# A change to a kernel

A Trainium2 kernel in raw Bass. Each change is traced through the code before it is run; then its result is given, and at the end why.

## The inputs

From the reference program:

~~~python
kernel_name = 'mk_adaln_ffn_d1_seqx_r4_237bf5'
_drawn_inputs = setup_inputs
def setup_inputs(seed: int=0):
    np.random.seed(seed)
    _w = jnp.asarray
    def _rec_inputs():
        import jax
        import jax.numpy as jnp
        _rk = jax.random.key(seed)
        x = -7.109e-05 + 0.9999 * jax.random.normal(jax.random.fold_in(_rk, 1), (128, 64, 1024), jnp.float32)
        _lenS = 64 - jax.random.randint(jax.random.fold_in(_rk, 7), (128,), 0, max(1, 64 // 4) + 1, jnp.int32)
        _lenS2 = 64 - jax.random.randint(jax.random.fold_in(_rk, 8), (128,), 0, max(1, 64 // 4) + 1, jnp.int32)
        itok_B_0_15 = jax.random.randint(jax.random.fold_in(_rk, 11), (128,), 0, 16, jnp.int32)
        return (x, itok_B_0_15)
    x, itok_B_0_15 = _rec_inputs()
    def _L0_cond_setup():
        import jax, jax.numpy as jnp
        import numpy as np
        B, C, T = (64, 64, 1024)
        S, D = (16, 64)
        key = jax.random.key(seed)
        k1, k2, k3 = jax.random.split(key, 3)
        x = jax.random.normal(k1, (B, C, T), dtype=jnp.float32)
        condition = jax.random.randint(k2, (B,), 0, S, dtype=jnp.int64)
        bound = float(np.sqrt(6.0 / C))
        weights = jax.random.uniform(k3, (S, C, D), dtype=jnp.float32, minval=-bound, maxval=bound)
        return {'x': x, 'condition': condition, 'weights': weights}
    _L0_cond_all = _L0_cond_setup()
    _L0_cond_in = {k: v for k, v in _L0_cond_all.items() if k in ('weights',)}
    del _L0_cond_all
    def _L0_ffn_setup():
        import jax, jax.numpy as jnp
        import numpy as np
        B, S, IN, OUT = (4, 512, 1024, 1024)
        key = jax.random.key(seed)
        k_x, k_w, k_s, k_b = jax.random.split(key, 4)
        x = jax.random.normal(k_x, (B, S, IN), dtype=jnp.float16)
        w_q = jax.random.randint(k_w, (IN, OUT), -128, 128, dtype=jnp.int32).astype(jnp.int8)
        scale = (jax.random.uniform(k_s, (OUT,), dtype=jnp.float32) * 0.02 + 0.001).astype(jnp.float16)
        bias = jax.random.normal(k_b, (OUT,), dtype=jnp.float16)
        return {'x': x, 'w_q': w_q, 'scale': scale, 'bias': bias}
    _L0_ffn_all = _L0_ffn_setup()
    _L0_ffn_in = {k: v for k, v in _L0_ffn_all.items() if k in ('w_q', 'scale', 'bias')}
    del _L0_ffn_all
    return {'x': x, 'itok_B_0_15': itok_B_0_15, 'L0_cond_weights': _L0_cond_in['weights'], 'L0_ffn_w_q': _L0_ffn_in['w_q'], 'L0_ffn_scale': _L0_ffn_in['scale'], 'L0_ffn_bias': _L0_ffn_in['bias']}
def setup_inputs(seed=0):
    import zlib
    import numpy as np
    out = dict(_drawn_inputs(seed))
    spreads = {}
    factors = {}
    for name, (base, spread) in spreads.items():
        noise = np.random.default_rng([zlib.crc32(name.encode()), seed]).standard_normal(out[name].shape)
        drawn = base * np.exp(spread * noise) if base else spread * noise
        out[name] = jnp.asarray(drawn.astype(out[name].dtype))
    for name, factor in factors.items():
        out[name] = (out[name] * factor).astype(out[name].dtype)
    return out
~~~

## The kernel

This version passes the check below.

~~~python
import concourse.bass as bass
from concourse import mybir
from contextlib import ExitStack
def cond_ffn_residual(
    nc: bass.Bass,
    x: bass.AP,
    cond: bass.AP,
    cond_w: bass.AP,
    w_q_words: bass.AP,
    scale: bass.AP,
    bias: bass.AP,
    out: bass.AP,
):
    fp32 = mybir.dt.float32
    fp32r = mybir.dt.float32r
    fp16 = mybir.dt.float16
    int8 = mybir.dt.int8
    int32 = mybir.dt.int32
    ALU = mybir.AluOpType
    ACT = mybir.ActivationFunctionType
    P = 128
    Q = 32
    NQ = P // Q
    B, C, T = x.shape
    _, S, D = cond_w.shape
    O = bias.shape[0]
    BP = P // C
    PAIRS = B // BP
    KT = T // P
    TQ = T // NQ
    NH = 512
    HALVES = O // NH
    SLOTS = 4
    ROUNDS = PAIRS // SLOTS
    TWO = 2
    GP = HALVES * BP
    DMA = 16
    WARM = 17
    WQ_BLOCKS = [(0, 2), (2, KT)]
    WQ_BLOCK_OF = [n for n, (lo, hi) in enumerate(WQ_BLOCKS) for _ in range(lo, hi)]
    LAST = PAIRS - 1
    KH = KT // 2
    x_pairs = x.rearrange("(n b) c t -> n (b c) t", b=BP)
    out_pairs = out.rearrange("(n b) d o -> n (b d) o", b=BP)
    wq_tiles = w_q_words.rearrange("(g k t) o -> g t k o", g=NQ, t=Q)
    def rows(b):
        return slice(b * C, (b + 1) * C)
    def cols(h):
        return slice(h * NH, (h + 1) * NH)
    def exists(pair):
        return 0 <= pair < PAIRS if isinstance(pair, int) else True
    def at_least(eng, semaphore, value):
        if not isinstance(value, int) or value > 0:
            eng.wait_ge(semaphore, value)
    ctx = ExitStack()
    with ctx:
        def sb(name, shape, dt):
            return ctx.enter_context(nc.sbuf_tensor(name, shape, dt))
        def pb(name, shape, dt):
            return ctx.enter_context(nc.psum_tensor(name, shape, dt))
        def sem(name):
            return ctx.enter_context(nc.semaphore(name))
        cond_sb = sb("cond_sb", [1, B], int32)
        table = sb("table", [P, S, D], fp32)
        parts = sb("parts", [P, S, 3 * D], fp32r)
        wq_words = sb("wq_words", [P, KT, O // 4], int32)
        wq_sb = wq_words[:, :, :].bitcast(int8)
        w16 = sb("w16", [P, KT, O], fp16)
        w = sb("w", [P, KT, O], fp32r)
        scale_bc = sb("scale_bc", [P, O], fp16)
        bias_bc = sb("bias_bc", [P, O], fp16)
        table_load = sb("table_load", [P, 1], fp32)
        idle = sb("idle", [P, NH], fp16)
        idle_r = sb("idle_r", [P, NH], fp32r)
        xq = [sb(f"xq{s}", [P, NQ, TQ], fp32) for s in range(SLOTS)]
        xt = [sb(f"xt{s}", [P, KT, P], fp32) for s in range(TWO)]
        xt_hi = [sb(f"xt_hi{s}", [P, KT, P], fp32r) for s in range(TWO)]
        xt_lo = [sb(f"xt_lo{s}", [P, KT, P], fp32r) for s in range(TWO)]
        gg = [[sb(f"gg{s}_{b}", [P, O], fp32r) for b in range(BP)] for s in range(TWO)]
        cw = [[sb(f"cw{s}_{b}", [P, 2 * D], fp32r) for b in range(BP)] for s in range(TWO)]
        low = sb("low", [P, O], fp32)
        both = [sb(f"both{s}", [P, O], fp32) for s in range(TWO)]
        res = [sb(f"res{s}", [P, O], fp32) for s in range(SLOTS)]
        g_ps = [[pb(f"g_ps{s}_{h}", [P, NH], fp32) for h in range(HALVES)] for s in range(TWO)]
        o_ps = [pb(f"o_ps{b}", [P, O], fp32) for b in range(BP)]
        s_cond = sem("cond_loaded")
        s_table = sem("table_loaded")
        s_scale = sem("scale_loaded")
        s_bias = sem("bias_loaded")
        s_wq = [sem(f"wq_loaded{n}") for n in range(len(WQ_BLOCKS))]
        s_w16 = sem("w16_ready")
        s_w = sem("w_ready")
        s_idle = sem("idle_zeroed")
        s_thi = sem("table_high_ready")
        s_tlo = sem("table_low_ready")
        s_xq = [sem(f"xq_loaded{s}") for s in range(SLOTS)]
        s_x = [sem(f"x_loaded{s}") for s in range(SLOTS)]
        s_first = {n: sem(f"first_pair_{n}") for n in ("xt", "xt_hi", "xt_lo")}
        s_xt = sem("xt_ready")
        s_xthi = sem("xt_hi_ready")
        s_xtlo = sem("xt_lo_ready")
        s_g = sem("g_half_done")
        s_ghi = sem("g_hi_ready")
        s_glo = sem("g_lo_ready")
        s_cw = sem("cw_ready")
        s_o = sem("o_batch_done")
        s_low = sem("low_ready")
        s_both = sem("both_ready")
        s_xb = sem("x_plus_bias_ready")
        s_res = sem("result_ready")
        s_last_o = sem("last_pair_o_done")
        s_last_sum = sem("last_pair_sum_ready")
        s_last_res = sem("last_pair_half_ready")
        s_last_out = sem("last_pair_half_stored")
        s_out = [sem(f"out_stored{s}") for s in range(SLOTS)]
        block = ctx.enter_context(nc.Block())
        def rounds(eng, period, extra):
            def one(r):
                for s in range(SLOTS):
                    period(r * SLOTS + s, s, r)
            one(0)
            with eng.Fori(1, ROUNDS - 1) as r:
                one(r)
            one(ROUNDS - 1)
            for s in range(extra):
                period(PAIRS + s, s, ROUNDS)
        @block.sync
        def _(sp):
            def pair_of(ap, pair):
                return ap[pair, :, :] if isinstance(pair, int) else (
                    ap[bass.ds(pair, 1), :, :].rearrange("a p t -> (a p) t"))
            def load_quarters(pair, s):
                for g in range(NQ):
                    sp.dma_start(xq[s][g * Q:(g + 1) * Q, :, :],
                                 pair_of(x_pairs, pair)[:, g * TQ:(g + 1) * TQ].rearrange("(q c) t -> c q t", q=NQ)
                                 ).then_inc(s_xq[s], DMA)
            def load_x(pair, s):
                sp.dma_start(res[s][:, :], pair_of(x_pairs, pair)).then_inc(s_x[s], DMA)
            def load_wq(n):
                lo, hi = WQ_BLOCKS[n]
                for g in range(NQ):
                    sp.dma_start(wq_words[g * Q:(g + 1) * Q, lo:hi, :], wq_tiles[g, :, lo:hi, :]
                                 ).then_inc(s_wq[n], DMA)
            sp.dma_start(scale_bc[:, :], scale.rearrange("(a o) -> a o", a=1).to_broadcast([P, O])
                         ).then_inc(s_scale, DMA)
            load_wq(0)
            load_wq(1)
            load_quarters(1, 1)
            load_quarters(2, 2)
            sp.dma_start(cond_sb[:, :], cond.rearrange("(a b) -> a b", a=1)).then_inc(s_cond, DMA)
            sp.dma_start(bias_bc[:, :], bias.rearrange("(a o) -> a o", a=1).to_broadcast([P, O])
                         ).then_inc(s_bias, DMA)
            load_x(0, 0)
            load_quarters(3, 3)
            def period(pair, s, r):
                if exists(pair + SLOTS):
                    sp.wait_ge(s_xt, pair + 1)
                    load_quarters(pair + SLOTS, s)
                if exists(pair + 1):
                    t = (s + 1) % SLOTS
                    at_least(sp, s_out[t], DMA * (r + (s + 1) // SLOTS))
                    load_x(pair + 1, t)
                if isinstance(pair, int) and pair - 2 == LAST:
                    sp.wait_ge(s_res, PAIRS)
                    sp.dma_start(out_pairs[LAST, :, cols(0)], res[LAST % SLOTS][:, cols(0)]).then_inc(s_last_out, DMA)
                    sp.wait_ge(s_last_res, BP)
                    sp.dma_start(out_pairs[LAST, :, cols(1)], res[LAST % SLOTS][:, cols(1)]).then_inc(s_last_out, DMA)
                elif exists(pair - 2):
                    t = (s - 2) % SLOTS
                    sp.wait_ge(s_res, pair - 1)
                    sp.dma_start(pair_of(out_pairs, pair - 2), res[t][:, :]).then_inc(s_out[t], DMA)
            rounds(sp, period, 2)
            for s in range(SLOTS):
                sp.wait_ge(s_out[s], DMA * (ROUNDS - (s == LAST % SLOTS)))
            sp.wait_ge(s_last_out, DMA * HALVES)
        @block.gpsimd
        def _(pool):
            def take_low(pair, two):
                pool.wait_ge(s_xt, pair + 1)
                pool.wait_ge(s_xthi, pair + 1)
                nc.gpsimd.tensor_tensor(xt_lo[two][:, :, :], xt[two][:, :, :], xt_hi[two][:, :, :].bitcast(fp32),
                                        ALU.subtract).then_inc(s_xtlo, 1)
            def period(pair, s, r):
                if exists(pair - 2):
                    t = (s - 2) % SLOTS
                    pool.wait_ge(s_xb, pair - 1)
                    pool.wait_ge(s_both, BP * (pair - 1))
                    c = cols(0) if isinstance(pair, int) and pair - 2 == LAST else slice(0, O)
                    nc.gpsimd.tensor_tensor(res[t][:, c], res[t][:, c], both[s % TWO][:, c], ALU.add
                                            ).then_inc(s_res, 1)
                if exists(pair + 1) and not (isinstance(pair, int) and pair == 0):
                    at_least(pool, s_g, HALVES * pair)
                    take_low(pair + 1, (s + 1) % TWO)
                if exists(pair):
                    if isinstance(pair, int) and pair == 0:
                        pool.wait_ge(s_w16, KT)
                        pool.wait_ge(s_bias, DMA)
                    pool.wait_ge(s_x[s], DMA * (r + 1))
                    nc.gpsimd.tensor_tensor(res[s][:, :], res[s][:, :], bias_bc[:, :], ALU.add
                                            ).then_inc(s_xb, 1)
            rounds(pool, period, 2)
        @block.scalar
        def _(act):
            def take_high(pair, two):
                act.wait_ge(s_xt, pair + 1)
                nc.scalar.activation(xt_hi[two][:, :, :], xt[two][:, :, :], ACT.Copy).then_inc(s_xthi, 1)
            def pick(pair, two):
                for b in range(BP):
                    c = act.value_load(cond_sb[0:1, bass.ds(pair * BP + b, 1)], min_val=0, max_val=S - 1)
                    nc.scalar.activation(cw[two][b][:, :],
                                         parts[:, bass.ds(c, 1), b * D:(b + 2) * D].bitcast(fp32)
                                         .rearrange("p a d -> p (a d)"), ACT.Copy).then_inc(s_cw, 1)
            def g_high(pair, two, h):
                act.wait_ge(s_g, HALVES * pair + h + 1)
                for b in range(BP):
                    nc.scalar.activation(gg[two][b][rows(b), cols(h)], g_ps[two][h][rows(b), :], ACT.Copy
                                         ).then_inc(s_ghi, 1)
            def widen(k):
                act.wait_ge(s_w16, k + 1)
                nc.scalar.activation(w[:, k, :], w16[:, k, :], ACT.Copy).then_inc(s_w, 1)
            def first_high(h):
                ks = slice(h * KH, (h + 1) * KH)
                act.wait_ge(s_xt if h else s_first["xt"], 1)
                nc.scalar.activation(xt_hi[0][:, ks, :], xt[0][:, ks, :], ACT.Copy
                                     ).then_inc(s_xthi if h else s_first["xt_hi"], 1)
            def table_high(at):
                nc.scalar.activation(parts[:, :, at:at + D], table[:, :, :], ACT.Copy).then_inc(s_thi, 1)
            for g in range(NQ):
                act.dma_start(xq[0][g * Q:(g + 1) * Q, :, :],
                              x_pairs[0, :, g * TQ:(g + 1) * TQ].rearrange("(q c) t -> c q t", q=NQ)
                              ).then_inc(s_xq[0], DMA)
            for b in range(BP):
                act.dma_start(table[rows(b), :, :], cond_w).then_inc(s_table, DMA)
            act.wait_ge(s_idle, 1)
            nc.scalar.activation(table_load[:, :], idle[:, 0:1], ACT.Copy)
            first_high(0)
            widen(0)
            first_high(1)
            widen(1)
            take_high(1, 1)
            widen(2)
            act.wait_ge(s_table, BP * DMA)
            table_high(0)
            for k in range(3, KT):
                widen(k)
            table_high(2 * D)
            def period(pair, s, r):
                if isinstance(pair, int) and pair == 0:
                    act.wait_ge(s_g, HALVES)
                    take_high(2, 0)
                    g_high(0, 0, 0)
                    g_high(0, 0, 1)
                    act.wait_ge(s_thi, 2)
                    act.wait_ge(s_tlo, 1)
                    act.wait_ge(s_cond, DMA)
                    pick(0, 0)
                    return
                if exists(pair - 1) and not (isinstance(pair, int) and pair == 1):
                    g_high(pair - 1, (s - 1) % TWO, 1)
                if exists(pair + 1) and not (isinstance(pair, int) and pair == 1):
                    at_least(act, s_g, HALVES * pair)
                    take_high(pair + 1, (s + 1) % TWO)
                if exists(pair):
                    at_least(act, s_o, BP * (pair - 1))
                    g_high(pair, s % TWO, 0)
                    pick(pair, s % TWO)
                if isinstance(pair, int) and pair - 1 == LAST:
                    for b in range(BP):
                        act.wait_ge(s_last_o, b + 1)
                        act.wait_ge(s_both, BP * LAST)
                        nc.scalar.activation(low[rows(b), cols(0)], o_ps[b][rows(1 - b), cols(0)], ACT.Copy
                                             ).then_inc(s_low, 1)
                elif exists(pair - 1):
                    for b in range(BP):
                        act.wait_ge(s_o, BP * (pair - 1) + b + 1)
                        at_least(act, s_both, BP * (pair - 2) + b + 1)
                        nc.scalar.activation(low[rows(b), :], o_ps[b][rows(1 - b), :], ACT.Copy
                                             ).then_inc(s_low, 1)
            rounds(act, period, 1)
        @block.vector
        def _(dve):
            nc.vector.memset(idle[:, :], 0.0).then_inc(s_idle, 1)
            nc.vector.memset(idle_r[:, :].bitcast(fp32), 0.0).then_inc(s_idle, 1)
            def transpose(pair, s, r, two):
                dve.wait_ge(s_xq[s], DMA * NQ * (r + 1))
                nc.vector.transpose(xt[two][:, :, :].rearrange("p j (q c) -> p q j c", c=Q),
                                    xq[s][:, :, :].rearrange("p q (j t) -> p q j t", t=Q)).then_inc(s_xt, 1)
            def g_low(pair, two, h):
                for b in range(BP):
                    dve.wait_ge(s_ghi, GP * pair + BP * h + b + 1)
                    nc.vector.tensor_tensor(gg[two][b][rows(1 - b), cols(h)], g_ps[two][h][rows(b), :],
                                            gg[two][b][rows(b), cols(h)].bitcast(fp32), ALU.subtract
                                            ).then_inc(s_glo, 1)
            def first_turn(h):
                dve.wait_ge(s_xq[0], DMA * NQ)
                nc.vector.transpose(
                    xt[0][:, h * KH:(h + 1) * KH, :].rearrange("p j (q c) -> p q j c", c=Q),
                    xq[0][:, :, h * KH * Q:(h + 1) * KH * Q].rearrange("p q (j t) -> p q j t", t=Q)
                ).then_inc(s_xt if h else s_first["xt"], 1)
            def first_low(h):
                ks = slice(h * KH, (h + 1) * KH)
                dve.wait_ge(s_xthi if h else s_first["xt_hi"], 1)
                dve.wait_ge(s_xt if h else s_first["xt"], 1)
                nc.vector.tensor_tensor(xt_lo[0][:, ks, :], xt[0][:, ks, :], xt_hi[0][:, ks, :].bitcast(fp32),
                                        ALU.subtract).then_inc(s_xtlo if h else s_first["xt_lo"], 1)
            def scale_w(k):
                if k == 0:
                    dve.wait_ge(s_scale, DMA)
                dve.wait_ge(s_wq[WQ_BLOCK_OF[k]], DMA * NQ)
                nc.vector.tensor_tensor(w16[:, k, :], wq_sb[:, k, :], scale_bc[:, :], ALU.mult).then_inc(s_w16, 1)
            first_turn(0)
            scale_w(0)
            first_low(0)
            first_turn(1)
            scale_w(1)
            transpose(1, 1, 0, 1)
            first_low(1)
            scale_w(2)
            dve.wait_ge(s_xt, 2)
            dve.wait_ge(s_xthi, 2)
            nc.vector.tensor_tensor(xt_lo[1][:, :, :], xt[1][:, :, :], xt_hi[1][:, :, :].bitcast(fp32),
                                    ALU.subtract).then_inc(s_xtlo, 1)
            for k in range(3, KT):
                scale_w(k)
            dve.wait_ge(s_xtlo, 1)
            transpose(2, 2, 0, 0)
            dve.wait_ge(s_table, BP * DMA)
            dve.wait_ge(s_thi, 1)
            nc.vector.tensor_tensor(parts[:, :, D:2 * D], table[:, :, :], parts[:, :, 0:D].bitcast(fp32),
                                    ALU.subtract).then_inc(s_tlo, 1)
            def period(pair, s, r):
                if isinstance(pair, int) and pair == 0:
                    g_low(0, 0, 0)
                    g_low(0, 0, 1)
                    return
                if exists(pair - 1) and not (isinstance(pair, int) and pair == 1):
                    g_low(pair - 1, (s - 1) % TWO, 1)
                if exists(pair + 2):
                    dve.wait_ge(s_xtlo, pair + 1)
                    transpose(pair + 2, (s + 2) % SLOTS, r + (s + 2) // SLOTS, s % TWO)
                if exists(pair):
                    g_low(pair, s % TWO, 0)
                if isinstance(pair, int) and pair - 1 == LAST:
                    at_least(dve, s_res, pair - 2)
                    for b in range(BP):
                        dve.wait_ge(s_last_o, b + 1)
                        dve.wait_ge(s_low, BP * LAST + b + 1)
                        nc.vector.tensor_tensor(both[LAST % TWO][rows(b), cols(0)], o_ps[b][rows(b), cols(0)],
                                                low[rows(b), cols(0)], ALU.add).then_inc(s_both, 1)
                    dve.wait_ge(s_xb, PAIRS)
                    end = res[LAST % SLOTS]
                    for b in range(BP):
                        dve.wait_ge(s_last_o, BP + b + 1)
                        nc.vector.tensor_tensor(end[rows(b), cols(1)], o_ps[b][rows(b), cols(1)],
                                                end[rows(b), cols(1)], ALU.add).then_inc(s_last_sum, 1)
                    for b in range(BP):
                        dve.wait_ge(s_last_sum, b + 1)
                        nc.vector.tensor_tensor(end[rows(b), cols(1)], o_ps[b][rows(1 - b), cols(1)],
                                                end[rows(b), cols(1)], ALU.add).then_inc(s_last_res, 1)
                elif exists(pair - 1):
                    at_least(dve, s_res, pair - 2)
                    for b in range(BP):
                        dve.wait_ge(s_o, BP * (pair - 1) + b + 1)
                        dve.wait_ge(s_low, BP * (pair - 1) + b + 1)
                        nc.vector.tensor_tensor(both[(s - 1) % TWO][rows(b), :], o_ps[b][rows(b), :],
                                                low[rows(b), :], ALU.add).then_inc(s_both, 1)
            rounds(dve, period, 1)
        @block.tensor
        def _(pe):
            def product(two, h, k):
                for part in (xt_hi, xt_lo):
                    last = nc.tensor.matmul(g_ps[two][h][:, :], part[two][:, k, :], w[:, k, cols(h)],
                                            start=(k == 0 and part is xt_hi),
                                            stop=(k == KT - 1 and part is xt_lo))
                if k == KT - 1:
                    last.then_inc(s_g, 1)
            def stage2(two, h):
                for k in range(KT):
                    product(two, h, k)
            def keep_warm(tile, count, columns=P):
                for _ in range(count):
                    nc.tensor.matmul(o_ps[0][0:columns, cols(0)], tile[:, 0:columns], tile[:, :], start=True, stop=True)
            def first_blocks(pair, k):
                pe.wait_ge(s_w, k + 1)
                for h in range(HALVES):
                    product(pair, h, k)
            def opening():
                pe.wait_ge(s_first["xt_hi"], 1)
                pe.wait_ge(s_first["xt_lo"], 1)
                first_blocks(0, 0)
                keep_warm(idle, 6)
                first_blocks(0, 1)
                pe.wait_ge(s_idle, 2)
                keep_warm(idle_r, 4, 96)
                for _ in range(3):
                    keep_warm(idle, 1)
                    keep_warm(idle_r, 1)
                first_blocks(0, 2)
                pe.wait_ge(s_xthi, 2)
                pe.wait_ge(s_xtlo, 2)
                first_blocks(1, 0)
                first_blocks(1, 1)
                first_blocks(0, 3)
                first_blocks(1, 2)
                for k in range(KH, KT):
                    first_blocks(0, k)
                for k in range(KH - 1, KT):
                    first_blocks(1, k)
                stage3(0, 0)
            def stage3_half(two, b, h):
                return nc.tensor.matmul(o_ps[b][:, cols(h)], cw[two][b][:, :], gg[two][b][:, cols(h)],
                                        start=True, stop=True)
            def stage3(pair, two):
                pe.wait_ge(s_ghi, GP * (pair + 1))
                pe.wait_ge(s_glo, GP * (pair + 1))
                pe.wait_ge(s_cw, BP * (pair + 1))
                at_least(pe, s_both, BP * pair)
                for b in range(BP):
                    for h in range(HALVES):
                        last = stage3_half(two, b, h)
                    last.then_inc(s_o, 1)
            pe.wait_ge(s_idle, 1)
            keep_warm(idle, WARM)
            def period(pair, s, r):
                if isinstance(pair, int) and pair == 0:
                    opening()
                    return
                if isinstance(pair, int) and pair == 1:
                    return
                if isinstance(pair, int) and pair - 1 == LAST:
                    pe.wait_ge(s_cw, BP * PAIRS)
                    pe.wait_ge(s_both, BP * LAST)
                    for h in range(HALVES):
                        for b in range(BP):
                            pe.wait_ge(s_ghi, GP * LAST + BP * h + b + 1)
                            pe.wait_ge(s_glo, GP * LAST + BP * h + b + 1)
                            stage3_half(LAST % TWO, b, h).then_inc(s_last_o, 1)
                    return
                pe.wait_ge(s_xthi, pair + 1)
                pe.wait_ge(s_xtlo, pair + 1)
                stage2(s % TWO, 0)
                stage3(pair - 1, (s - 1) % TWO)
                stage2(s % TWO, 1)
            rounds(pe, period, 1)
_INS = ['x', 'itok_B_0_15', 'L0_cond_weights', 'L0_ffn_w_q', 'L0_ffn_scale', 'L0_ffn_bias']
_OUTS = [((128, 64, 1024), 'float32')]
def kernel(**inputs):
    import numpy as _np
    import concourse.bacc as _bacc
    from concourse import mybir as _mybir
    from concourse.bass_utils import run_bass_kernel_spmd as _run
    nc = _bacc.Bacc("TRN2", target_bir_lowering=False, num_devices=1)
    arrays, args = {}, []
    for name in _INS:
        a = _np.ascontiguousarray(inputs[name])
        if a.dtype == _np.int8:
            a = a.view(_np.int32)
        if name == 'L0_cond_weights':
            a = _np.ascontiguousarray(a.transpose(1, 0, 2))
        arrays[f"in_{name}_dram"] = a
        args.append(nc.dram_tensor(f"in_{name}_dram", a.shape, _mybir.dt.from_np(a.dtype), kind="ExternalInput").ap())
    for i, (shape, dtype) in enumerate(_OUTS):
        dt = _mybir.dt.from_np(_np.dtype(dtype))
        args.append(nc.dram_tensor(f"out_{i}_dram", shape, dt, kind="ExternalOutput").ap())
    cond_ffn_residual(nc, *args)
    r = _run(nc, [arrays], core_ids=[0])
    got = tuple(r.results[0][f"out_{i}_dram"] for i in range(len(_OUTS)))
    return got[0]
~~~

## The check

Each version is built for the chip and then run in the instruction-level simulator with its race detector on. The run must end, and the outputs must be finite and agree with the reference within bounds. A version can fail by a data race, a semaphore race, a deadlock, NaN or inf, wrong values, a read of memory that it has not written, or a refusal by the build. The simulator fills memory that was never written with NaN and refuses most reads of bytes that still belong to an earlier tile.

## Change 1, to the kernel above

~~~diff
--- before.py
+++ after.py
@@ -35,9 +35,10 @@
     TWO = 2
     GP = HALVES * BP
     DMA = 16
-    WARM = 17
-    WQ_BLOCKS = [(0, 2), (2, KT)]
+    WARM = (5, 18, 4)
+    WQ_BLOCKS = [(0, 2), (2, 4), (4, KT)]
     WQ_BLOCK_OF = [n for n, (lo, hi) in enumerate(WQ_BLOCKS) for _ in range(lo, hi)]
+    GROUPS = [0, 2, 1, 3]
     LAST = PAIRS - 1
     KH = KT // 2
     x_pairs = x.rearrange("(n b) c t -> n (b c) t", b=BP)
@@ -67,11 +68,11 @@
         wq_sb = wq_words[:, :, :].bitcast(int8)
         w16 = sb("w16", [P, KT, O], fp16)
         w = sb("w", [P, KT, O], fp32r)
-        scale_bc = sb("scale_bc", [P, O], fp16)
+        scale_rows = sb("scale_rows", [P, O], fp16)
+        one_row = sb("one_row", [P, P], fp16)
         bias_bc = sb("bias_bc", [P, O], fp16)
         table_load = sb("table_load", [P, 1], fp32)
         idle = sb("idle", [P, NH], fp16)
-        idle_r = sb("idle_r", [P, NH], fp32r)
         xq = [sb(f"xq{s}", [P, NQ, TQ], fp32) for s in range(SLOTS)]
         xt = [sb(f"xt{s}", [P, KT, P], fp32) for s in range(TWO)]
         xt_hi = [sb(f"xt_hi{s}", [P, KT, P], fp32r) for s in range(TWO)]
@@ -86,6 +87,9 @@
         s_cond = sem("cond_loaded")
         s_table = sem("table_loaded")
         s_scale = sem("scale_loaded")
+        s_scale_zero = sem("scale_rows_zeroed")
+        s_one = sem("one_row_ready")
+        s_scale_ps = sem("scale_spread")
         s_bias = sem("bias_loaded")
         s_wq = [sem(f"wq_loaded{n}") for n in range(len(WQ_BLOCKS))]
         s_w16 = sem("w16_ready")
@@ -129,29 +133,37 @@
             def pair_of(ap, pair):
                 return ap[pair, :, :] if isinstance(pair, int) else (
                     ap[bass.ds(pair, 1), :, :].rearrange("a p t -> (a p) t"))
+            def load_group(pair, s, g):
+                sp.dma_start(xq[s][g * Q:(g + 1) * Q, :, :],
+                             pair_of(x_pairs, pair)[:, g * TQ:(g + 1) * TQ].rearrange("(q c) t -> c q t", q=NQ)
+                             ).then_inc(s_xq[s], DMA)
             def load_quarters(pair, s):
-                for g in range(NQ):
-                    sp.dma_start(xq[s][g * Q:(g + 1) * Q, :, :],
-                                 pair_of(x_pairs, pair)[:, g * TQ:(g + 1) * TQ].rearrange("(q c) t -> c q t", q=NQ)
-                                 ).then_inc(s_xq[s], DMA)
+                for g in GROUPS:
+                    load_group(pair, s, g)
             def load_x(pair, s):
                 sp.dma_start(res[s][:, :], pair_of(x_pairs, pair)).then_inc(s_x[s], DMA)
-            def load_wq(n):
+            def load_wq(n, g):
                 lo, hi = WQ_BLOCKS[n]
-                for g in range(NQ):
-                    sp.dma_start(wq_words[g * Q:(g + 1) * Q, lo:hi, :], wq_tiles[g, :, lo:hi, :]
-                                 ).then_inc(s_wq[n], DMA)
-            sp.dma_start(scale_bc[:, :], scale.rearrange("(a o) -> a o", a=1).to_broadcast([P, O])
+                sp.dma_start(wq_words[g * Q:(g + 1) * Q, lo:hi, :], wq_tiles[g, :, lo:hi, :]).then_inc(s_wq[n], DMA)
+            sp.dma_start(scale_rows[0:Q, :], scale.rearrange("(a o) -> a o", a=1).to_broadcast([Q, O])
                          ).then_inc(s_scale, DMA)
-            load_wq(0)
-            load_wq(1)
+            for g in (2, 3):
+                load_wq(0, g)
+            for g in (2, 3):
+                load_group(0, 0, g)
+            for g in GROUPS:
+                load_wq(1, g)
             load_quarters(1, 1)
+            for g in GROUPS:
+                load_wq(2, g)
+            for b in range(BP):
+                sp.dma_start(table[rows(b), :, :], cond_w).then_inc(s_table, DMA)
+            sp.dma_start(cond_sb[:, :], cond.rearrange("(a b) -> a b", a=1)).then_inc(s_cond, DMA)
             load_quarters(2, 2)
-            sp.dma_start(cond_sb[:, :], cond.rearrange("(a b) -> a b", a=1)).then_inc(s_cond, DMA)
+            load_quarters(3, 3)
             sp.dma_start(bias_bc[:, :], bias.rearrange("(a o) -> a o", a=1).to_broadcast([P, O])
                          ).then_inc(s_bias, DMA)
             load_x(0, 0)
-            load_quarters(3, 3)
             def period(pair, s, r):
                 if exists(pair + SLOTS):
                     sp.wait_ge(s_xt, pair + 1)
@@ -180,24 +192,49 @@
                 pool.wait_ge(s_xthi, pair + 1)
                 nc.gpsimd.tensor_tensor(xt_lo[two][:, :, :], xt[two][:, :, :], xt_hi[two][:, :, :].bitcast(fp32),
                                         ALU.subtract).then_inc(s_xtlo, 1)
+            def add_both(pair, t, two, c):
+                pool.wait_ge(s_xb, pair + 1)
+                pool.wait_ge(s_both, BP * (pair + 1))
+                nc.gpsimd.tensor_tensor(res[t][:, c], res[t][:, c], both[two][:, c], ALU.add).then_inc(s_res, 1)
+            def add_bias(s, r):
+                pool.wait_ge(s_x[s], DMA * (r + 1))
+                nc.gpsimd.tensor_tensor(res[s][:, :], res[s][:, :], bias_bc[:, :], ALU.add).then_inc(s_xb, 1)
+            def first_low(pair, h):
+                ks = slice(h * KH, (h + 1) * KH)
+                if pair == 0:
+                    pool.wait_ge(s_xthi if h else s_first["xt_hi"], 1)
+                    pool.wait_ge(s_xt if h else s_first["xt"], 1)
+                else:
+                    pool.wait_ge(s_xthi, 2)
+                    pool.wait_ge(s_xt, 2)
+                nc.gpsimd.tensor_tensor(xt_lo[pair][:, ks, :], xt[pair][:, ks, :], xt_hi[pair][:, ks, :].bitcast(fp32),
+                                        ALU.subtract).then_inc(s_xtlo if h else s_first["xt_lo"], 1)
+            for pair in range(TWO):
+                for h in range(2):
+                    first_low(pair, h)
+            take_low(2, 0)
+            pool.wait_ge(s_bias, DMA)
+            add_bias(0, 0)
+            pool.wait_ge(s_g, HALVES * 2)
+            take_low(3, 1)
+            add_bias(1, 0)
+            add_both(0, 0, 0, slice(0, O))
+            add_bias(2, 0)
+            pool.wait_ge(s_g, HALVES * 3)
+            take_low(4, 0)
+            add_both(1, 1, 1, slice(0, O))
+            add_bias(3, 0)
             def period(pair, s, r):
+                if isinstance(pair, int) and pair < SLOTS:
+                    return
                 if exists(pair - 2):
-                    t = (s - 2) % SLOTS
-                    pool.wait_ge(s_xb, pair - 1)
-                    pool.wait_ge(s_both, BP * (pair - 1))
                     c = cols(0) if isinstance(pair, int) and pair - 2 == LAST else slice(0, O)
-                    nc.gpsimd.tensor_tensor(res[t][:, c], res[t][:, c], both[s % TWO][:, c], ALU.add
-                                            ).then_inc(s_res, 1)
-                if exists(pair + 1) and not (isinstance(pair, int) and pair == 0):
-                    at_least(pool, s_g, HALVES * pair)
+                    add_both(pair - 2, (s - 2) % SLOTS, s % TWO, c)
+                if exists(pair + 1):
+                    pool.wait_ge(s_g, HALVES * pair)
                     take_low(pair + 1, (s + 1) % TWO)
                 if exists(pair):
-                    if isinstance(pair, int) and pair == 0:
-                        pool.wait_ge(s_w16, KT)
-                        pool.wait_ge(s_bias, DMA)
-                    pool.wait_ge(s_x[s], DMA * (r + 1))
-                    nc.gpsimd.tensor_tensor(res[s][:, :], res[s][:, :], bias_bc[:, :], ALU.add
-                                            ).then_inc(s_xb, 1)
+                    add_bias(s, r)
             rounds(pool, period, 2)
         @block.scalar
         def _(act):
@@ -225,43 +262,59 @@
                                      ).then_inc(s_xthi if h else s_first["xt_hi"], 1)
             def table_high(at):
                 nc.scalar.activation(parts[:, :, at:at + D], table[:, :, :], ACT.Copy).then_inc(s_thi, 1)
-            for g in range(NQ):
+            def take_down(pair):
+                for b in range(BP):
+                    act.wait_ge(s_o, BP * pair + b + 1)
+                    at_least(act, s_both, BP * (pair - 1) + b + 1)
+                    nc.scalar.activation(low[rows(b), :], o_ps[b][rows(1 - b), :], ACT.Copy).then_inc(s_low, 1)
+            lo, hi = WQ_BLOCKS[0]
+            for g in (0, 1):
+                act.dma_start(wq_words[g * Q:(g + 1) * Q, lo:hi, :], wq_tiles[g, :, lo:hi, :]).then_inc(s_wq[0], DMA)
+            for g in (0, 1):
                 act.dma_start(xq[0][g * Q:(g + 1) * Q, :, :],
                               x_pairs[0, :, g * TQ:(g + 1) * TQ].rearrange("(q c) t -> c q t", q=NQ)
                               ).then_inc(s_xq[0], DMA)
-            for b in range(BP):
-                act.dma_start(table[rows(b), :, :], cond_w).then_inc(s_table, DMA)
             act.wait_ge(s_idle, 1)
             nc.scalar.activation(table_load[:, :], idle[:, 0:1], ACT.Copy)
+            widen(0)
             first_high(0)
-            widen(0)
+            widen(1)
             first_high(1)
-            widen(1)
             take_high(1, 1)
-            widen(2)
+            for k in range(2, 5):
+                widen(k)
             act.wait_ge(s_table, BP * DMA)
             table_high(0)
-            for k in range(3, KT):
+            for k in range(5, KT):
                 widen(k)
             table_high(2 * D)
+            act.wait_ge(s_g, HALVES)
+            take_high(2, 0)
+            for h in range(HALVES):
+                g_high(0, 0, h)
+            act.wait_ge(s_thi, 2)
+            act.wait_ge(s_tlo, 1)
+            act.wait_ge(s_cond, DMA)
+            pick(0, 0)
+            for h in range(HALVES):
+                g_high(1, 1, h)
+            pick(1, 1)
+            take_high(3, 1)
+            take_down(0)
+            g_high(2, 0, 0)
+            pick(2, 0)
+            g_high(2, 0, 1)
+            take_down(1)
             def period(pair, s, r):
-                if isinstance(pair, int) and pair == 0:
-                    act.wait_ge(s_g, HALVES)
-                    take_high(2, 0)
-                    g_high(0, 0, 0)
-                    g_high(0, 0, 1)
-                    act.wait_ge(s_thi, 2)
-                    act.wait_ge(s_tlo, 1)
-                    act.wait_ge(s_cond, DMA)
-                    pick(0, 0)
-                    return
-                if exists(pair - 1) and not (isinstance(pair, int) and pair == 1):
+                if isinstance(pair, int) and pair < 3:
+                    return
+                if exists(pair - 1) and not (isinstance(pair, int) and pair == 3):
                     g_high(pair - 1, (s - 1) % TWO, 1)
-                if exists(pair + 1) and not (isinstance(pair, int) and pair == 1):
-                    at_least(act, s_g, HALVES * pair)
+                if exists(pair + 1):
+                    act.wait_ge(s_g, HALVES * pair)
                     take_high(pair + 1, (s + 1) % TWO)
                 if exists(pair):
-                    at_least(act, s_o, BP * (pair - 1))
+                    act.wait_ge(s_o, BP * (pair - 1))
                     g_high(pair, s % TWO, 0)
                     pick(pair, s % TWO)
                 if isinstance(pair, int) and pair - 1 == LAST:
@@ -271,16 +324,15 @@
                         nc.scalar.activation(low[rows(b), cols(0)], o_ps[b][rows(1 - b), cols(0)], ACT.Copy
                                              ).then_inc(s_low, 1)
                 elif exists(pair - 1):
-                    for b in range(BP):
-                        act.wait_ge(s_o, BP * (pair - 1) + b + 1)
-                        at_least(act, s_both, BP * (pair - 2) + b + 1)
-                        nc.scalar.activation(low[rows(b), :], o_ps[b][rows(1 - b), :], ACT.Copy
-                                             ).then_inc(s_low, 1)
+                    take_down(pair - 1)
             rounds(act, period, 1)
         @block.vector
         def _(dve):
             nc.vector.memset(idle[:, :], 0.0).then_inc(s_idle, 1)
-            nc.vector.memset(idle_r[:, :].bitcast(fp32), 0.0).then_inc(s_idle, 1)
+            nc.vector.memset(scale_rows[Q:P, :], 0.0).then_inc(s_scale_zero, 1)
+            nc.vector.memset(one_row[:, :], 0.0).then_inc(s_one, 1)
+            dve.wait_ge(s_one, 1)
+            nc.vector.memset(one_row[0:1, :], 1.0).then_inc(s_one, 1)
             def transpose(pair, s, r, two):
                 dve.wait_ge(s_xq[s], DMA * NQ * (r + 1))
                 nc.vector.transpose(xt[two][:, :, :].rearrange("p j (q c) -> p q j c", c=Q),
@@ -297,30 +349,24 @@
                     xt[0][:, h * KH:(h + 1) * KH, :].rearrange("p j (q c) -> p q j c", c=Q),
                     xq[0][:, :, h * KH * Q:(h + 1) * KH * Q].rearrange("p q (j t) -> p q j t", t=Q)
                 ).then_inc(s_xt if h else s_first["xt"], 1)
-            def first_low(h):
-                ks = slice(h * KH, (h + 1) * KH)
-                dve.wait_ge(s_xthi if h else s_first["xt_hi"], 1)
-                dve.wait_ge(s_xt if h else s_first["xt"], 1)
-                nc.vector.tensor_tensor(xt_lo[0][:, ks, :], xt[0][:, ks, :], xt_hi[0][:, ks, :].bitcast(fp32),
-                                        ALU.subtract).then_inc(s_xtlo if h else s_first["xt_lo"], 1)
             def scale_w(k):
                 if k == 0:
-                    dve.wait_ge(s_scale, DMA)
+                    dve.wait_ge(s_scale_ps, HALVES)
                 dve.wait_ge(s_wq[WQ_BLOCK_OF[k]], DMA * NQ)
-                nc.vector.tensor_tensor(w16[:, k, :], wq_sb[:, k, :], scale_bc[:, :], ALU.mult).then_inc(s_w16, 1)
+                nc.vector.tensor_tensor(w16[:, k, :], wq_sb[:, k, :], o_ps[1][:, :], ALU.mult).then_inc(s_w16, 1)
+            def add_up(pair, two):
+                at_least(dve, s_res, pair - 1)
+                for b in range(BP):
+                    dve.wait_ge(s_o, BP * pair + b + 1)
+                    dve.wait_ge(s_low, BP * pair + b + 1)
+                    nc.vector.tensor_tensor(both[two][rows(b), :], o_ps[b][rows(b), :], low[rows(b), :], ALU.add
+                                            ).then_inc(s_both, 1)
+            scale_w(0)
             first_turn(0)
-            scale_w(0)
-            first_low(0)
+            scale_w(1)
             first_turn(1)
-            scale_w(1)
             transpose(1, 1, 0, 1)
-            first_low(1)
-            scale_w(2)
-            dve.wait_ge(s_xt, 2)
-            dve.wait_ge(s_xthi, 2)
-            nc.vector.tensor_tensor(xt_lo[1][:, :, :], xt[1][:, :, :], xt_hi[1][:, :, :].bitcast(fp32),
-                                    ALU.subtract).then_inc(s_xtlo, 1)
-            for k in range(3, KT):
+            for k in range(2, KT):
                 scale_w(k)
             dve.wait_ge(s_xtlo, 1)
             transpose(2, 2, 0, 0)
@@ -328,12 +374,21 @@
             dve.wait_ge(s_thi, 1)
             nc.vector.tensor_tensor(parts[:, :, D:2 * D], table[:, :, :], parts[:, :, 0:D].bitcast(fp32),
                                     ALU.subtract).then_inc(s_tlo, 1)
+            dve.wait_ge(s_xtlo, 2)
+            transpose(3, 3, 0, 1)
+            for pair in range(TWO):
+                for h in range(HALVES):
+                    g_low(pair, pair, h)
+            add_up(0, 0)
+            dve.wait_ge(s_xtlo, 3)
+            transpose(4, 0, 1, 0)
+            for h in range(HALVES):
+                g_low(2, 0, h)
+            add_up(1, 1)
             def period(pair, s, r):
-                if isinstance(pair, int) and pair == 0:
-                    g_low(0, 0, 0)
-                    g_low(0, 0, 1)
-                    return
-                if exists(pair - 1) and not (isinstance(pair, int) and pair == 1):
+                if isinstance(pair, int) and pair < 3:
+                    return
+                if exists(pair - 1) and not (isinstance(pair, int) and pair == 3):
                     g_low(pair - 1, (s - 1) % TWO, 1)
                 if exists(pair + 2):
                     dve.wait_ge(s_xtlo, pair + 1)
@@ -358,12 +413,7 @@
                         nc.vector.tensor_tensor(end[rows(b), cols(1)], o_ps[b][rows(1 - b), cols(1)],
                                                 end[rows(b), cols(1)], ALU.add).then_inc(s_last_res, 1)
                 elif exists(pair - 1):
-                    at_least(dve, s_res, pair - 2)
-                    for b in range(BP):
-                        dve.wait_ge(s_o, BP * (pair - 1) + b + 1)
-                        dve.wait_ge(s_low, BP * (pair - 1) + b + 1)
-                        nc.vector.tensor_tensor(both[(s - 1) % TWO][rows(b), :], o_ps[b][rows(b), :],
-                                                low[rows(b), :], ALU.add).then_inc(s_both, 1)
+                    add_up(pair - 1, (s - 1) % TWO)
             rounds(dve, period, 1)
         @block.tensor
         def _(pe):
@@ -377,36 +427,43 @@
             def stage2(two, h):
                 for k in range(KT):
                     product(two, h, k)
-            def keep_warm(tile, count, columns=P):
+            def keep_warm(count):
                 for _ in range(count):
-                    nc.tensor.matmul(o_ps[0][0:columns, cols(0)], tile[:, 0:columns], tile[:, :], start=True, stop=True)
+                    nc.tensor.matmul(o_ps[0][:, cols(0)], idle[:, 0:P], idle[:, :], start=True, stop=True)
             def first_blocks(pair, k):
                 pe.wait_ge(s_w, k + 1)
                 for h in range(HALVES):
                     product(pair, h, k)
+            def spread_scale():
+                pe.wait_ge(s_scale, DMA)
+                pe.wait_ge(s_scale_zero, 1)
+                pe.wait_ge(s_one, 2)
+                for h in range(HALVES):
+                    nc.tensor.matmul(o_ps[1][:, cols(h)], one_row[:, :], scale_rows[:, cols(h)], start=True, stop=True
+                                     ).then_inc(s_scale_ps, 1)
             def opening():
+                keep_warm(WARM[0])
+                spread_scale()
+                keep_warm(WARM[1])
                 pe.wait_ge(s_first["xt_hi"], 1)
                 pe.wait_ge(s_first["xt_lo"], 1)
                 first_blocks(0, 0)
-                keep_warm(idle, 6)
                 first_blocks(0, 1)
-                pe.wait_ge(s_idle, 2)
-                keep_warm(idle_r, 4, 96)
-                for _ in range(3):
-                    keep_warm(idle, 1)
-                    keep_warm(idle_r, 1)
+                keep_warm(WARM[2])
                 first_blocks(0, 2)
                 pe.wait_ge(s_xthi, 2)
-                pe.wait_ge(s_xtlo, 2)
+                pe.wait_ge(s_first["xt_lo"], 2)
                 first_blocks(1, 0)
                 first_blocks(1, 1)
                 first_blocks(0, 3)
                 first_blocks(1, 2)
+                pe.wait_ge(s_xtlo, 1)
                 for k in range(KH, KT):
                     first_blocks(0, k)
-                for k in range(KH - 1, KT):
+                first_blocks(1, 3)
+                pe.wait_ge(s_xtlo, 2)
+                for k in range(KH, KT):
                     first_blocks(1, k)
-                stage3(0, 0)
             def stage3_half(two, b, h):
                 return nc.tensor.matmul(o_ps[b][:, cols(h)], cw[two][b][:, :], gg[two][b][:, cols(h)],
                                         start=True, stop=True)
@@ -420,7 +477,6 @@
                         last = stage3_half(two, b, h)
                     last.then_inc(s_o, 1)
             pe.wait_ge(s_idle, 1)
-            keep_warm(idle, WARM)
             def period(pair, s, r):
                 if isinstance(pair, int) and pair == 0:
                     opening()
@@ -438,6 +494,11 @@
                     return
                 pe.wait_ge(s_xthi, pair + 1)
                 pe.wait_ge(s_xtlo, pair + 1)
+                if isinstance(pair, int) and pair == 2:
+                    for h in range(HALVES):
+                        stage2(0, h)
+                        stage3(h, h)
+                    return
                 stage2(s % TWO, 0)
                 stage3(pair - 1, (s - 1) % TWO)
                 stage2(s % TWO, 1)
~~~

### Trace

1. The hunks in order.
 - Constants: WARM becomes a triple, WQ_BLOCKS has three blocks, GROUPS is a load order.
 - Buffers: scale_bc and idle_r go; scale_rows [P,O] fp16 and one_row [P,P] fp16 arrive. Semaphores s_scale_zero, s_one and s_scale_ps are new.
 - sync: loads are reordered; scale goes to scale_rows[0:32]; half of pair 0 and of wq block 0 moves to the scalar queue; table loads come here.
 - gpsimd: first_low for pairs 0 and 1, then an unrolled opening through period 3.
 - scalar: unrolled opening through period 2, with widen before first_high.
 - vector: new memsets, scale_w reads o_ps[1], add_up, unrolled opening.
 - tensor: spread_scale, new opening order, period 2 special.

2. Sizes. B=128, C=64, BP=2, PAIRS=64, KT=8, TQ=256, HALVES=2, GP=4, ROUNDS=16. SBUF: idle_r (2 KiB) and scale_bc (2 KiB) go, scale_rows (2 KiB) and one_row (256 B) arrive, so the total shrinks. WQ_BLOCK_OF = [0,0,1,1,2,2,2,2]; s_wq is sized by len(WQ_BLOCKS)=3.

3. Scale path. scale_rows[0:32] is written by one DMA, s_scale reaches 16; `memset(scale_rows[Q:P, :], 0.0)` covers 32..127. one_row: zero all, then `dve.wait_ge(s_one, 1)`, then row 0 to 1.0. The memset starts at partition 32 over 96 partitions: can an engine access span that? The Trainium skill does not forbid it; it says that quadrants are 32-partition groups. The base code writes res and gg at partition 64 only over 64. The skill pages give no size limit at start 32, so the range stays unproven as a fault. PE waits s_scale 16, s_scale_zero 1, s_one 2. The product is 1.0*scale[o] from row 0, zeros elsewhere, exact in fp32. Each half is one 2 KiB bank.

4. scale_w: in0 int8 SBUF, in1 fp32 PSUM [P,1024], out fp16. Only one PSUM input, two banks in one read; the base also reads o_ps[b][rows, :] over 1024. Values: int8*fp16 scale rounded to fp16, identical to before. Does anyone overwrite o_ps[1] before scale_w(7) ends? keep_warm writes o_ps[0] only. The first stage3 write to o_ps[1] is in period 2, after s_ghi >= 4, s_cw >= 2, hence after s_g of pair 0, which needs w all widened, hence s_w16 = 8. Closed by that chain.

5. PE opening. s_first["xt_lo"] now receives increments from first_low(0,0) and first_low(1,0), both gpsimd in queue order; s_xtlo from (0,1) and (1,1). PE waits first xt_lo >= 1, then first_blocks(0,0..2) use k 0..2, within KH=4. Then s_xthi >= 2: increments are first_high(1) and take_high(1,1), so all of pair 0 and pair 1 high is ready. s_first xt_lo >= 2 gives pair 1 low k 0..3. Uses (1,0),(1,1),(0,3),(1,2) fit. s_xtlo >= 1 precedes (0,4..7). Then (1,3) needs only first half. s_xtlo >= 2 precedes (1,4..7). s_w waits are k+1 and satisfied in scalar order.

6. Does accumulation interleave safely? g_ps[0] and g_ps[1] occupy four banks, each with one start. g_ps[0][h] last product increments s_g: order of increments is pair 0 h 0,1, then pair 1 h 0,1, so s_g = 4 after opening. That matches HALVES*pair+h+1.

7. s_xtlo meaning elsewhere: pair 0 ->1, pair 1 ->2, take_low(2,0) ->3. The semaphore is still one per pair, all gpsimd. Vector `dve.wait_ge(s_xtlo, 1)` then transpose(2) over xt[0]: first_low(0,0) precedes (0,1) on gpsimd, but queue order is not completion across Q7 cores. A semaphore's increment follows the completion of all eight cores for that instruction; each core does its share of instruction N before N+1, so the earlier one has also finished. xt_hi[0] reads xt[0] earlier: s_xthi>=1 was waited on by gpsimd first_low(0,1), and the s_first xt_hi one likewise. Closed through the chain.

8. xt_hi[0] overwrite by take_high(2,0): scalar waits s_g >= 2 (all pair 0 products, PE in order) and s_xt >= 3. s_xt counts first_turn(1)=1, pair 1=2, pair 2=3. xt_hi[0] readers: PE, and gpsimd first_low(0), whose s_xtlo 1 PE waited on. xt_lo[0] overwrite by take_low(2,0) waits only s_xt>=3 and s_xthi>=3; s_xthi 3 follows s_g>=2. Closed by that transitive line.

9. take_high(3,1) on scalar follows g_high(1,1,1), which waits s_g>=4, so pair 1 products are done; take_high waits s_xt>=4. xt_lo[1] by take_low(3,1): s_g>=4 waited explicitly. transpose(3,3,0,1) waits s_xtlo>=2 and the loads; xt[1] readers are take_high(1,1) and first_low(1), both done. transpose(4,0,1,0) waits s_xtlo>=3 and s_xq[0] >= 128; SP period 0 sends pair 4 after s_xt>=1. That wait means first_turn(1), and first_turn(0) precedes it in the same strict FIFO. Closed.

10. s_xq[0] now gets increments from two queues, 4*16=64, all needed. Pair 4 is issued after s_xt>=1, so no mixing. s_wq[0] likewise 64 from SP and ACT. Other s_xq slots: 64 each from SP.

11. Deadlock trace. ACT: table_load waits idle; widen(0) needs s_w16 1; DVE does scale_w(0), first_turn(0), scale_w(1), first_turn(1), transpose(1): no ACT dependence beyond the loads that ACT issues before its first wait. scale_w(0) needs spread_scale, after five warm matmuls. ACT table_high(0) needs only loads. DVE's s_xtlo>=1 needs pool, which needs ACT first_high. transpose(2) then s_thi>=1, s_tlo. `s_xtlo>=2` needs take_high(1,1). ACT take_high(2,0) needs s_xt 3 (DVE before its tlo). ACT pick(0) waits s_tlo, fine. DVE transpose(3) is before g_low(0); pool take_low(2) needs s_xthi 3. Fine.
 PE period 2: s_xthi>=3, s_xtlo>=3, stage2(0,0) overwrites g_ps[0][0].

12. Is g_ps[0][0] drained by then? Base: pair 2's stage2(0,0) ran after stage3(0,0), which waited s_ghi>=4 and s_glo>=4. Now stage3(0,0) is moved out of opening into period 2, after stage2(0,0). Waits before stage2(0,0) are s_xthi>=3 and s_xtlo>=3 only. The readers of g_ps[0][0] are ACT g_high(0,0,0) and DVE g_low(0,0,0). ACT order is `take_high(2, 0)` first, then g_high(0,0,h). So s_xthi=3 precedes the drain, and s_xtlo=3 follows from xt_hi alone. DVE g_low(0) sits after transpose(3), later still.

13. Could another chain hold PE? s_g for pair 1: PE finishes opening pair 1 itself without awaiting the drain; its operands come from s_w and s_xtlo 2. s_w=8 precedes ACT's take_high(2). So nothing on PE's path waits s_ghi or s_glo of pair 0 before stage2(0,0). Its `start=True` matmul may overwrite g_ps[0][0] while g_high or g_low reads it, on the same bank. PE does have pair 1's last blocks to run after s_g=2, which may leave time, but no semaphore carries it. g_ps[0][1] is covered: stage3(0,0) runs before stage2(0,1).

14. Does the base rule carry over in steady state? Period 3: stage2(1,0) follows stage3(1,1) in period 2, which waited s_ghi>=8 and s_glo>=8. Closed. Only pair 2 half 0 is exposed.

15. Remaining openings. ACT g_high(2,0,0) writes gg[0] after take_down(0), which waited s_o 2. ACT pick(1,1) fills fresh cw[1]; pick(2,0) after s_o 2. low overwrite in take_down(1) waits s_both 1,2. stage3(1) waits s_both>=2, needing take_down(0) and DVE add_up(0): both come before any need of s_o 4. ACT take_high(3,1) precedes take_down(0) and needs s_xt 4, available. No cycle found.

16. Weighing: values and counts hold, but PE's first write to g_ps[0][0] for pair 2 has no order after ACT's and DVE's reads of pair 0. A race detector goes by order and not by timing, so the forecast is a data race on that PSUM bank.

Verdict before the run: it fails with a data race (chance of passing: 6 in 100).

### Result

The version was refused by the build.

~~~text
AssertionError: Memset output 0 (scale_rows) accesses 96 partitions starting at partition 32; an SBUF/PSUM operand of a non-DMA instruction must start at partition 0 (up to 128 partitions), 64 (up to 64) or 32 or 96 (up to 32)
  line 526, in kernel: cond_ffn_residual(nc, *args)
  line 329, in cond_ffn_residual: @block.vector
  line 332, in _: nc.vector.memset(scale_rows[Q:P, :], 0.0).then_inc(s_scale_zero, 1)
~~~

## Trying a fix

The message says that output 0 of a memset, `scale_rows`, covers 96 partitions from partition 32. Since `Q` is 32 and `P` is 128, `scale_rows[Q:P, :]`, a line the change added, asks for exactly that. A start at 32 may cover at most 32 partitions and a start at 64 at most 64. The range therefore has to be split at 64, and PE has to wait for both memsets. Step 3 left this open. No other printed compute operand breaks the rule. The refusal also hid the unordered overwrite in steps 12 and 13: pair 2's `stage2(0, 0)` does not wait for the drain of `g_ps[0][0]`. Waiting for `BP` increments of `s_ghi` and `s_glo` there supplies that order and keeps `stage3(0, 0)` where the change put it.

~~~diff
--- before.py
+++ after.py
@@ -330,5 +330,6 @@
         def _(dve):
             nc.vector.memset(idle[:, :], 0.0).then_inc(s_idle, 1)
-            nc.vector.memset(scale_rows[Q:P, :], 0.0).then_inc(s_scale_zero, 1)
+            nc.vector.memset(scale_rows[Q:2 * Q, :], 0.0).then_inc(s_scale_zero, 1)
+            nc.vector.memset(scale_rows[2 * Q:P, :], 0.0).then_inc(s_scale_zero, 1)
             nc.vector.memset(one_row[:, :], 0.0).then_inc(s_one, 1)
             dve.wait_ge(s_one, 1)
@@ -437,5 +438,5 @@
             def spread_scale():
                 pe.wait_ge(s_scale, DMA)
-                pe.wait_ge(s_scale_zero, 1)
+                pe.wait_ge(s_scale_zero, 2)
                 pe.wait_ge(s_one, 2)
                 for h in range(HALVES):
@@ -496,4 +497,6 @@
                 pe.wait_ge(s_xtlo, pair + 1)
                 if isinstance(pair, int) and pair == 2:
+                    pe.wait_ge(s_ghi, BP)
+                    pe.wait_ge(s_glo, BP)
                     for h in range(HALVES):
                         stage2(0, h)
~~~

The two memsets cover 32 to 63 and 64 to 127, both legal, and PE's count rises to 2 with them. The new PE waits count both reads of `g_ps[0][0]` on each engine. ACT and DVE reach those reads without needing anything from PE beyond its opening, so no cycle arises. No buffer is added. The remaining risk is another fault behind the refusal, such as an order in the unrolled openings that the trace accepted too readily. Chance of passing: 85 in 100.

The patched version passed the check.

The run confirms that the build accepts the split memset and that the patched version gives correct values in the simulator; it was not run on a chip. The patch cures the refusal and keeps the change. The pair 2 waits were not tested alone, so no run shows the race. The `s_ghi` wait adds no order, since `g_low` waits for those counts before raising `s_glo`.

## Why change 1 failed

The deciding rule is the builder's limit on the partitions of a non-DMA operand, printed in the message; it is checked while the Vector block is traced, before anything runs. Before the change, `scale_bc` was filled on all partitions by one broadcast DMA, which the rule does not cover, and `idle` and `idle_r` were zeroed from partition 0, so no memset came near the limit.

On a chip. The build refuses this version, so no program exists and nothing reaches a chip.

The trace in hindsight. Step 3 asked the right question, whether an engine may access that span, but left it as "stays unproven as a fault", and step 16 dropped it. The passing kernel gave a warning: its compute operands on part of the partitions start at 0 or 64, and none starts at 32. That should have kept a build refusal in the ranking, ahead of any fault that needs a run.

Steps 12 to 14 named a second fault, the missing wait before pair 2's `stage2(0, 0)`. The printed waits support it, and the patched version adds waits at exactly that place. That a race would have been reported there is likely, but no run had the memset mended without those waits.

Step 1 has one move the wrong way round. The scalar queue loaded all four quarters of pair 0 before the change, and the change moves quarters 2 and 3 to the sync queue with `load_group(0, 0, g)`; only the half of wq block 0 moves to the scalar queue. Step 10's counts are not affected.

To carry over. When a change adds a compute operand on a partition sub-range, check its start and its length together: by this message, it must start at partition 0, 32, 64 or 96; a start at 0 allows up to 128 partitions, a start at 32 or 96 at most 32 and a start at 64 at most 64. Settle a build rule before weighing faults that need the kernel to run.
